# A change to a kernel

A Trainium2 kernel in Tile for eight cores. Each change is traced through the code before it is run; then its result is given, and at the end why.

## The inputs

From the reference program:

~~~python
kernel_name = 'mk_macaron_d1_jaxref_r2_1cf9a4'
~~~

The reference program's inputs, by name, type and shape, before any split over the cores:

~~~text
L0_attn_x: bfloat16 [4, 2048, 512]
L0_attn_ln_w: bfloat16 [512]
L0_attn_ln_b: bfloat16 [512]
L0_attn_W_in: bfloat16 [2048, 512]
L0_attn_W_conv: bfloat16 [1024, 4]
L0_attn_b_conv: bfloat16 [1024]
L0_attn_W_xproj: bfloat16 [64, 1024]
L0_attn_W_dt: bfloat16 [1024, 32]
L0_attn_b_dt: bfloat16 [1024]
L0_attn_A_log: bfloat16 [1024, 16]
L0_attn_D_skip: bfloat16 [1024]
L0_attn_W_out: bfloat16 [512, 1024]
L0_ffn_W_r: bfloat16 [512, 512]
L0_ffn_W_k: bfloat16 [512, 512]
L0_ffn_W_v: bfloat16 [512, 512]
L0_ffn_mu_r: bfloat16 [512]
L0_ffn_mu_k: bfloat16 [512]
~~~

## The kernel

This version passes the check below.

~~~python
import numpy as np
import concourse.bass as bass
from concourse import mybir
from concourse.libnrt import (
    PhysicalAddress,
    get_dma_mask_from_physical,
    logical_to_physical_core_id,
)
BF = mybir.dt.bfloat16
F32 = mybir.dt.float32
ALU = mybir.AluOpType
ACT = mybir.ActivationFunctionType
POOL = mybir.EngineType.Pool
SP = mybir.EngineType.SP
P = 128
L = 2048
D = 512
TS = [256, 512, 512, 512, 256]
NCH = len(TS)
OFF = [sum(TS[:c]) for c in range(NCH)]
TM = max(TS)
HM = TM // 2
N = 16
EPS = 1e-5
GRP = 4
NG = N // GRP
def input_shard_spec():
    b = ("core_a", "core_b")
    return {
        "L0_attn_x": (b, None, None),
        "L0_attn_W_conv": ("hbm", None),
        "L0_attn_b_conv": ("hbm",),
        "L0_attn_W_xproj": (None, "hbm"),
        "L0_attn_W_dt": ("hbm", None),
        "L0_attn_b_dt": ("hbm",),
        "L0_attn_A_log": ("hbm", None),
        "L0_attn_D_skip": ("hbm",),
    }
def _narrow(mask, n):
    out = 0
    for i in range(16):
        if mask >> i & 1 and n:
            out |= 1 << i
            n -= 1
    return out
def _phys(logical):
    return logical_to_physical_core_id(logical)
class Arm:
    def __init__(self, arm):
        self.arm = arm
        self.rank = arm.logical % 8
        self.base = arm.logical - self.rank
        self.h = self.rank % 2
        self.b = self.rank // 2
    def phys(self, rank):
        return PhysicalAddress.from_phys(_phys(self.base + rank), node_id=self.arm.node_id_4)
    def mask(self, src, dst, n):
        s, d = _phys(self.base + src), _phys(self.base + dst)
        if s == d:
            return _narrow(0xFFFF, n)
        return _narrow(get_dma_mask_from_physical(s, d), n)
    def dst(self, rank, n):
        pa = self.phys(rank)
        return dict(pid=pa.pnc, routing_id=pa.rid, dma_engine_mask=self.mask(self.rank, rank, n))
def kernel(tc, ins, outs):
    nc = tc.nc
    from contextlib import ExitStack
    with ExitStack() as st:
        K(tc, nc, ins, outs, st).run()
DG = (P + 1) * GRP
NE = 8
AHEAD_A = 5
AHEAD_X = 3
LAG = 5
class K:
    def __init__(self, tc, nc, ins, outs, st):
        self.tc, self.nc, self.ins, self.out, self.st = tc, nc, ins, outs[0], st
        self.x1r, self.fr, self.xts = {}, {}, {}
    def run(self):
        tc, nc, st = self.tc, self.nc, self.st
        self.W = st.enter_context(tc.tile_pool(name="w", bufs=1))
        self.S = st.enter_context(tc.tile_pool(name="s", bufs=2))
        self.PS = st.enter_context(tc.tile_pool(name="ps", bufs=2, space=bass.MemoryType.PSUM))
        self.DR = st.enter_context(tc.tile_pool(name="dr", bufs=2, space=bass.MemoryType.DRAM))
        W = self.W
        self.xn_all = [W.tile([P, 2, 4 * HM], BF, name=f"xn_all{c}") for c in range(2)]
        self.dbl_in = [W.tile([P, TM // P, 64], F32, name=f"dbl_in{c}") for c in range(3)]
        self.y_all = [W.tile([P, 2, 4 * HM], BF, name=f"y_all{c}") for c in range(2)]
        self.halo_in = [W.tile([P, 4], BF, name=f"halo_in{c}") for c in range(NCH + 1)]
        self.obuf = self.DR.tile([8, NCH, P, HM // P, D], BF, name="obuf", bufs=1)
        nc.gpsimd.memset(self.halo_in[0][:], 0.0)
        shared = [t[:] for t in self.xn_all + self.dbl_in + self.y_all + self.halo_in]
        shared.append(self.obuf[:])
        with tc.collective(replica_groups=[list(range(8))], shared_outs=shared, sems=5 * NCH) as cc:
            self.cc = cc
            with tc.manual_schedule():
                self.body()
    def sem(self, kind, c):
        return self.cc.sems["xdyho".index(kind) * NCH + c]
    def wk(self, shape, dtype, name="wk"):
        return self.PS.tile(shape, dtype, name=name, tag="wk", bufs=3)
    def setup(self):
        nc, W, S, ins = self.nc, self.W, self.S, self.ins
        pid = nc.sync.partition_id()
        h = pid % 2
        self.h = h
        self.load_x(0)
        hx = S.tile([P, D], BF, name="hx", tag="xb_b", bufs=2)
        x = ins["L0_attn_x"]
        nc.sync.dma_start(out=hx[0:1, :], in_=x[0][TS[0] // 2 - 1:TS[0] // 2, :])
        def nat(src, shape, eng):
            t = S.tile(shape, BF, name="nat", tag="hh", bufs=4)
            eng.dma_start(out=t[:], in_=src)
            return t
        def sq(key):
            return ins[key][:].rearrange("(j p) c -> p j c", p=P)
        def raw(name, key, n, eng):
            t = W.tile([P, n], BF, name=name + "_b")
            eng.dma_start(out=t[:], in_=ins[key][:].rearrange("(k p) -> p k", p=P))
            return t
        muk_b = raw("muk", "L0_ffn_mu_k", 4, nc.scalar)
        natk = nat(sq("L0_ffn_W_k"), [P, 4, D], nc.scalar)
        mur_b = raw("mur", "L0_ffn_mu_r", 4, nc.scalar)
        natr = nat(sq("L0_ffn_W_r"), [P, 4, D], nc.sync)
        tab = np.zeros((8, P, 1), np.float32)
        for r in range(8):
            tab[r, :, 0] = r % 2
        tab = nc.inline_tensor(tab, name="half_masks")
        hm = W.tile([P, 1], F32, name="hm")
        nc.sync.dma_start(out=hm[:], in_=tab[bass.ds(pid, 1)].squeeze(0))
        for c in range(1, NCH):
            nc.sync.dma_start(out=hx[c:c + 1, :], in_=x[0][bass.ds(h * (TS[c] // 2) + OFF[c] - 1, 1), :])
        lnw_b = raw("lnw", "L0_attn_ln_w", 4, nc.scalar)
        lnb_b = raw("lnb", "L0_attn_ln_b", 4, nc.scalar)
        wcb = W.tile([P, 4, 4], BF, name="wcb")
        nc.scalar.dma_start(out=wcb[:], in_=ins["L0_attn_W_conv"][:].rearrange("(k p) j -> p k j", p=P))
        bconv_b = raw("bconv", "L0_attn_b_conv", 4, nc.scalar)
        natx = S.tile([P, D], BF, name="natx", tag="u", bufs=2)
        wx = ins["L0_attn_W_xproj"]
        nc.sync.dma_start(out=natx[0:32, :], in_=wx[0:32, :])
        nc.sync.dma_start(out=natx[32:48, :], in_=wx[48:64, :])
        nc.sync.dma_start(out=natx[48:64, :], in_=wx[32:48, :])
        natd = W.tile([P, 4, 32], BF, name="natd")
        nc.scalar.dma_start(out=natd[:], in_=ins["L0_attn_W_dt"][:].rearrange("(k p) r -> p k r", p=P))
        alb = W.tile([P, 4, N], BF, name="alb")
        nc.sync.dma_start(out=alb[:], in_=ins["L0_attn_A_log"][:].rearrange("(k p) n -> p k n", p=P))
        bdt_b = raw("bdt", "L0_attn_b_dt", 4, nc.scalar)
        dsk_b = raw("dsk", "L0_attn_D_skip", 4, nc.scalar)
        ident32 = S.tile([P, P], F32, name="ident32", bufs=1, tag="x2")
        nc.gpsimd.memset(ident32[:], 0.0)
        nc.gpsimd.affine_select(out=ident32[:], in_=ident32[:], compare_op=ALU.not_equal, fill=1.0,
                                base=0, pattern=[[-1, P]], channel_multiplier=1)
        self.ident = W.tile([P, P], BF, name="ident")
        nc.gpsimd.tensor_copy(self.ident[:], ident32[:])
        self.state = W.tile([P, 4, N], F32, name="state")
        nc.gpsimd.memset(self.state[:], 0.0)
        self.mhalf = W.tile([P, 2], F32, name="mhalf")
        nc.gpsimd.memset(self.mhalf[:], -0.5)
        self.carry = W.tile([P, 4, 3], BF, name="carry")
        nc.gpsimd.memset(self.carry[:], 0.0)
        xt = self.xts[0]
        nb = TS[0] // 2 // P
        self.xb0 = []
        for i in range(nb):
            self.xb0.append(list(self.norm(xt[:, i, :], "_f"))[1])
        def f32(src, n, name):
            t = W.tile([P, n], F32, name=name)
            nc.vector.tensor_copy(t[:], src[:])
            return t
        def one_minus(src, name):
            t = W.tile([P, 4], F32, name=name)
            nc.vector.tensor_scalar(out=t[:], in0=src[:], scalar1=-1.0, scalar2=1.0, op0=ALU.mult, op1=ALU.add)
            return t
        muk = f32(muk_b, 4, "muk")
        muk1 = one_minus(muk, "muk1")
        mur = f32(mur_b, 4, "mur")
        mur1 = one_minus(mur, "mur1")
        self.nev = 0
        def evac(out, in_, scale=None, eng=None):
            self.nev += 1
            e = eng or ("a" if self.nev % 2 else "v")
            if e == "a":
                if scale is None:
                    nc.scalar.copy(out=out, in_=in_)
                else:
                    nc.scalar.activation(out, in_, ACT.Identity, scale=scale)
            else:
                if scale is None:
                    nc.vector.tensor_copy(out, in_)
                else:
                    nc.vector.tensor_scalar(out=out, in0=in_, scalar1=scale, scalar2=None, op0=ALU.mult)
        def transpose_in(natt, emit):
            for k in range(4):
                ps = self.wk([P, 4 * P], BF)
                for j in range(4):
                    nc.tensor.transpose(out=ps[:, j * P:(j + 1) * P], in_=natt[:, j, k * P:(k + 1) * P],
                                        identity=self.ident[:])
                emit(k, ps)
        self.wrm, self.wrp, self.wkm, self.wkp, self.wv = (
            W.tile([P, 4, D], BF, name=n) for n in ("wrm", "wrp", "wkm", "wkp", "wv"))
        def two(dm, dp, m, m1):
            def emit(k, ps):
                evac(dm[:, k, :], ps[:], m[:, k:k + 1], "a")
                evac(dp[:, k, :], ps[:], m1[:, k:k + 1], "v")
            return emit
        transpose_in(natk, two(self.wkm, self.wkp, muk, muk1))
        natv = nat(sq("L0_ffn_W_v"), [P, 4, D], nc.sync)
        self.halo = W.tile([P, 4, NCH], BF, name="halo")
        xb8 = list(self.norm(hx[0:NCH, :], "_b", NCH))[1]
        ps = self.wk([P, 4, 8], BF)
        for k in range(4):
            nc.tensor.transpose(out=ps[:, k, 0:NCH], in_=xb8[:, k * P:(k + 1) * P], identity=self.ident[:NCH, :NCH])
        nc.vector.tensor_copy(self.halo[:], ps[:, :, 0:NCH])
        nc.vector.tensor_scalar(out=self.halo[:, :, 0], in0=self.halo[:, :, 0], scalar1=hm[:, 0:1], scalar2=None,
                                op0=ALU.mult)
        transpose_in(natr, two(self.wrm, self.wrp, mur, mur1))
        def src_in(z):
            return ins["L0_attn_W_in"][bass.ds(h * D + z * 2 * D, D), :].rearrange("(j p) c -> p j c", p=P)
        nat0 = nat(src_in(0), [P, 4, D], nc.sync)
        transpose_in(natv, lambda k, ps: evac(self.wv[:, k, :], ps[:], 0.25))
        nat1 = nat(src_in(1), [P, 4, D], nc.sync)
        lnw = f32(lnw_b, 4, "lnw")
        self.win = W.tile([P, 4, 2, D], BF, name="win")
        self.bin = W.tile([P, 2, 4], F32, name="bin")
        def rest():
            for z, natt in enumerate((nat0, nat1)):
                bps = self.PS.tile([P, 4], F32, name="bps", tag="yp", bufs=1)
                for k in range(4):
                    ps = self.wk([P, 4 * P], BF)
                    for j in range(4):
                        nc.tensor.transpose(out=ps[:, j * P:(j + 1) * P], in_=natt[:, j, k * P:(k + 1) * P],
                                            identity=self.ident[:])
                    raw_t = S.tile([P, D], BF, name="raww", tag="th_b", bufs=2)
                    nc.scalar.copy(out=raw_t[:], in_=ps[:])
                    nc.gpsimd.tensor_scalar(out=self.win[:, k, z, :], in0=raw_t[:], scalar1=lnw[:, k:k + 1],
                                            scalar2=1.0, op0=ALU.mult, op1=ALU.mult)
                    for j in range(4):
                        nc.tensor.matmul(bps[:, j:j + 1], raw_t[:, j * P:(j + 1) * P], lnb_b[:, k:k + 1],
                                         start=(k == 0 and j == 0), stop=(k == 3), skip_group_check=True)
                    yield
                nc.vector.tensor_copy(self.bin[:, z, :], bps[:])
            wc = f32(wcb[:].rearrange("p k j -> p (k j)"), 16, "wc")
            self.bconv = f32(bconv_b, 4, "bconv")
            self.convd = W.tile([P, 4, 4, P], BF, name="convd")
            for k in range(4):
                for j in range(4):
                    nc.gpsimd.tensor_scalar(out=self.convd[:, k, j, :], in0=self.ident[:],
                                            scalar1=wc[:, 4 * k + j:4 * k + j + 1],
                                            scalar2=1.0, op0=ALU.mult, op1=ALU.mult)
            yield
            self.wx = W.tile([P, 4, 64], BF, name="wx")
            ps = self.wk([P, 4, 64], BF)
            for k in range(4):
                nc.tensor.transpose(out=ps[:, k, :], in_=natx[0:64, k * P:(k + 1) * P], identity=self.ident[:64, :64])
            nc.vector.tensor_copy(self.wx[:], ps[:])
            self.wdt = W.tile([32, 4, P], BF, name="wdt")
            ps = self.wk([32, 4, P], BF)
            for k in range(4):
                nc.tensor.transpose(out=ps[:, k, :], in_=natd[:, k, :], identity=self.ident[:])
            nc.vector.tensor_copy(self.wdt[:], ps[:])
            yield
            self.A = W.tile([P, 4, N], F32, name="A")
            nc.scalar.activation(self.A[:], alb[:], ACT.Exp)
            nc.vector.tensor_scalar(out=self.A[:], in0=self.A[:], scalar1=-1.0, scalar2=None, op0=ALU.mult)
            self.bdt = f32(bdt_b, 4, "bdt")
            dsk = f32(dsk_b, 4, "dsk")
            self.dskd = W.tile([P, 4, P], BF, name="dskd")
            for k in range(4):
                nc.gpsimd.tensor_scalar(out=self.dskd[:, k, :], in0=self.ident[:], scalar1=dsk[:, k:k + 1],
                                        scalar2=1.0, op0=ALU.mult, op1=ALU.mult)
            yield
        return rest()
    def late(self):
        nc, W, S = self.nc, self.W, self.S
        self.wout = W.tile([P, 2, 4, D], BF, name="wout")
        ts = []
        for o in range(2):
            off = self.h * D if o == 0 else (1 - self.h) * D
            t = S.tile([P, 4, D], BF, name="nat", tag=("y", "x2")[o], bufs=1)
            nc.sync.dma_start(out=t[:], in_=self.ins["L0_attn_W_out"][:, bass.ds(off, D)].rearrange(
                "(j p) c -> p j c", p=P))
            ts.append(t)
        zero = S.tile([P, DG], BF, name="zero", tag="th_b", bufs=2)
        nc.gpsimd.memset(zero[:], 0.0)
        self.dz = [self.DR.tile([NG * TM // P, P * DG], BF, name=f"dz{i}", bufs=1) for i in range(2)]
        for i in (1, 0):
            nc.sync.dma_start(out=self.dz[i][:].rearrange("r (t s) -> t r s", s=DG),
                              in_=zero[:].unsqueeze(1).to_broadcast([P, NG * TM // P, DG]))
        for _ in range(4):
            yield
        for o in range(2):
            for k in range(4):
                ps = self.wk([P, D], BF)
                for j in range(4):
                    nc.tensor.transpose(out=ps[:, j * P:(j + 1) * P], in_=ts[o][:, j, k * P:(k + 1) * P],
                                        identity=self.ident[:])
                nc.scalar.copy(out=self.wout[:, o, k, :], in_=ps[:])
                yield
    def load_x(self, c):
        nc, H = self.nc, TS[c] // 2
        xt = self.S.tile([P, HM // P, D], BF, name="xt", tag="xt", bufs=1)
        src = self.ins["L0_attn_x"][0][bass.ds(self.h * H + OFF[c], H), :].rearrange("(i p) d -> p i d", p=P)
        nc.sync.dma_start(out=xt[:, 0:H // P, :], in_=src)
        self.xts[c] = xt
    def stats(self, a, who, p=P):
        nc = self.nc
        bs = self.S.tile([P, 6], F32, name="bs", tag="bs" + who, bufs=2)
        mv = self.S.tile([P, 2], F32, name="mv", tag="mv" + who, bufs=3)
        nc.vector.bn_stats(out=bs[:p, :], in_=a)
        nc.vector.bn_aggr(out=mv[:p, :], in_=bs[:p, :])
        return mv
    def norm(self, a, who, p=P):
        mv = self.stats(a, who, p)
        r = self.S.tile([P, 2], F32, name="rr", tag="rr" + who, bufs=2)
        self.nc.vector.tensor_scalar(out=r[:p, 1:2], in0=mv[:p, 1:2], scalar1=EPS, scalar2=None, op0=ALU.add)
        self.nc.gpsimd.tensor_tensor(out=r[:p, 0:1], in0=r[:p, 1:2], in1=self.mhalf[:p, 0:1], op=ALU.pow)
        yield
        xb = self.S.tile([P, D], BF, name="xb", tag="xb" + who, bufs=2)
        self.nc.vector.tensor_scalar(out=xb[:p, :], in0=a, scalar1=mv[:p, 0:1], scalar2=r[:p, 0:1],
                                     op0=ALU.subtract, op1=ALU.mult)
        yield xb[:p, :]
    def to_channels(self, src, i, dst):
        nc = self.nc
        ps = self.wk([P, 4, P], BF)
        for k in range(4):
            nc.tensor.transpose(out=ps[:, k, :], in_=src[:, k * P:(k + 1) * P], identity=self.ident[:])
        nc.scalar.copy(out=dst[:, :, i * P:(i + 1) * P], in_=ps[:])
    def ffn(self, xnT, H, fast, emit, who):
        nc, S = self.nc, self.S
        nb, mg = H // P, 512 // H
        ka = S.tile([P, 4, HM], BF, name="ka", tag="ka" + who, bufs=1)
        krs = []
        def square(m, kr):
            eng = nc.vector if fast else nc.gpsimd
            eng.tensor_tensor(out=ka[:, m:m + mg, :H], in0=kr, in1=kr, op=ALU.mult)
        for m2 in range(0, 4, mg):
            ps = self.wk([P, mg, H], F32)
            for mi in range(mg):
                m = m2 + mi
                for k in range(4):
                    nc.tensor.matmul(ps[:, mi, :], self.wkm[:, k, m * P:(m + 1) * P], xnT[:, k, 1:H + 1],
                                     start=(k == 0), stop=False)
                for k in range(4):
                    nc.tensor.matmul(ps[:, mi, :], self.wkp[:, k, m * P:(m + 1) * P], xnT[:, k, 0:H],
                                     start=False, stop=(k == 3))
                if mi % (mg // 2) == mg // 2 - 1 and mi < mg - 1:
                    yield "hold"
            kr = S.tile([P, mg * H], BF, name="kr", tag="kr" + who, bufs=1)
            kr = kr[:].rearrange("p (m t) -> p m t", m=mg)
            nc.scalar.activation(kr, ps[:], ACT.Relu)
            yield
            square(m2, kr)
        ths = []
        for i in range(nb):
            ps = self.wk([P, D], F32)
            for k in range(4):
                nc.tensor.matmul(ps[:], xnT[:, k, 1 + i * P:1 + (i + 1) * P], self.wrm[:, k, :],
                                 start=(k == 0), stop=False)
            yield "hold"
            for k in range(4):
                nc.tensor.matmul(ps[:], xnT[:, k, i * P:(i + 1) * P], self.wrp[:, k, :], start=False, stop=(k == 3))
            th = S.tile([P, D], BF, name="th", tag="th" + who, bufs=2)
            nc.scalar.activation(th[:], ps[:], ACT.Tanh, scale=0.5)
            ths.append(th)
            yield
        def block(i):
            ps = self.wk([P, D], F32)
            for k in range(4):
                nc.tensor.matmul(ps[:], ka[:, k, i * P:(i + 1) * P], self.wv[:, k, :], start=(k == 0), stop=(k == 3))
            yield "hold"
            yield "hold"
            g = S.tile([P, D], F32, name="g", tag="g" + who, bufs=2 if who == "_f" else 1)
            nc.vector.scalar_tensor_tensor(out=g[:], in0=ths[i][:], scalar=1.0, in1=ps[:], op0=ALU.add, op1=ALU.mult)
            if not fast:
                yield
            yield from emit(i, g)
        yield from self.stagger([block(i) for i in range(nb)], 2)
    def stagger(self, gens, gap):
        live, step = [], 0
        while gens or live:
            if gens and step % gap == 0:
                live.append(gens.pop(0))
            said = []
            for g in list(live):
                w = next(g, "end")
                if w == "end":
                    live.remove(g)
                else:
                    said.append(w)
            if said or gens:
                yield "hold" if "hold" in said else None
            step += 1
    def front(self, c, rest=None):
        nc, S, tc, cc = self.nc, self.S, self.tc, self.cc
        T = TS[c]
        H, nb, nt = T // 2, T // 2 // P, T // P
        fast = rest is not None
        eng = nc.vector if fast else nc.gpsimd
        xt = self.xts[c]
        xnT = S.tile([P, 4, HM + 1], BF, name="xnT", tag="xnT_f", bufs=1)
        nc.scalar.copy(out=xnT[:, :, 0:1], in_=self.halo[:, :, c:c + 1])
        def start(i):
            if c == 0:
                xb = self.xb0[i]
            else:
                norm = self.norm(xt[:, i, :], "_f")
                next(norm)
                yield
                yield
                yield
                xb = next(norm)
                yield
            self.to_channels(xb, i, xnT[:, :, 1:])
            yield
        yield from self.stagger([start(i) for i in range(nb)], 1)
        x1r = S.tile([P, HM // P, D], BF, name="x1r", tag="x1r", bufs=3)
        self.x1r[c] = x1r
        xs_flat = S.tile([P, 4 * HM], BF, name="xs_own", tag="xs_own", bufs=1)[:, :4 * H]
        xs_own = xs_flat.rearrange("p (k t) -> p k t", k=4)
        def emit(i, g):
            eng.tensor_tensor(out=g[:], in0=g[:], in1=xt[:, i, :], op=ALU.add)
            if not fast:
                yield
                yield
            mv = self.stats(g[:], "_f")
            tq = S.tile([P, 3], F32, name="tq", tag="tq", bufs=2)
            sc = S.tile([P, 6], F32, name="sc", tag="sc", bufs=2)
            nc.vector.tensor_scalar(out=tq[:, 0:1], in0=mv[:, 1:2], scalar1=EPS, scalar2=None, op0=ALU.add)
            nc.vector.reciprocal(out=tq[:, 2:3], in_=tq[:, 0:1])
            nc.vector.tensor_scalar(out=tq[:, 1:2], in0=mv[:, 1:2], scalar1=tq[:, 2:3], scalar2=EPS,
                                    op0=ALU.mult, op1=ALU.add)
            nc.gpsimd.tensor_tensor(out=sc[:, 0:2], in0=tq[:, 0:2], in1=self.mhalf[:, 0:2], op=ALU.pow)
            eng.tensor_tensor(out=sc[:, 3:4], in0=sc[:, 0:1], in1=sc[:, 1:2], op=ALU.mult)
            xb = S.tile([P, D], BF, name="xb", tag="xb_f", bufs=2)
            if fast:
                nc.vector.tensor_scalar(out=xb[:], in0=g[:], scalar1=mv[:, 0:1], scalar2=sc[:, 3:4],
                                        op0=ALU.subtract, op1=ALU.mult)
            nc.gpsimd.tensor_scalar(out=sc[:, 4:5], in0=sc[:, 0:1], scalar1=1.0, scalar2=1.0, op0=ALU.add, op1=ALU.mult)
            nc.gpsimd.tensor_scalar(out=sc[:, 5:6], in0=sc[:, 0:1], scalar1=mv[:, 0:1], scalar2=-1.0,
                                    op0=ALU.mult, op1=ALU.mult)
            if not fast:
                yield
                yield
                yield
                nc.vector.tensor_scalar(out=xb[:], in0=g[:], scalar1=mv[:, 0:1], scalar2=sc[:, 3:4],
                                        op0=ALU.subtract, op1=ALU.mult)
                yield
            self.to_channels(xb, i, xs_own)
            nc.scalar.activation(x1r[:, i, :], g[:], ACT.Identity, scale=sc[:, 4:5], bias=sc[:, 5:6])
            yield
        yield from self.ffn(xnT, H, fast, emit, "_f")
        if c + 1 < NCH:
            self.load_x(c + 1)
        yield
        xf = self.xn_all[c % 2][:, :, :4 * H]
        xa = xf.rearrange("p f (k t) -> p f k t", k=4)
        for arm in tc.SwitchCoreId([POOL], n=128):
            a = Arm(arm)
            for r in (a.rank ^ 1, a.rank):
                cc.remote_dma(xf[:, a.h], xs_flat, remote_sem=self.sem("x", c), **a.dst(r, NE))
        cc.wait_inc(self.sem("x", c), 2 * NE, acquire=[xf])
        if rest is not None:
            for _ in rest:
                pass
        for _ in range(5):
            yield
        xs = S.tile([P, 4, TM + 3], BF, name="xs", tag="xs", bufs=1)
        xc, zs, de, uT = [], [], [], []
        nc.scalar.copy(out=xs[:, :, 0:3], in_=self.carry[:])
        for m in range(4):
            ps = self.wk([P, 2, H], F32)
            for k in range(4):
                nc.tensor.matmul(ps[:], self.win[:, k, 0, m * P:(m + 1) * P], xa[:, :, k, :],
                                 start=(k == 0), stop=(k == 3))
            nc.scalar.activation(xs[:, m, 3:3 + T].rearrange("p (f t) -> p f t", f=2), ps[:], ACT.Identity,
                                 bias=self.bin[:, 0, m:m + 1])
            yield
        nc.scalar.copy(out=self.carry[:], in_=xs[:, :, T:T + 3])
        def batch(mm, act):
            pss = []
            yield "want"
            for m in range(4):
                if m == 3:
                    yield "lock"
                    act(0, pss[0])
                ps = self.wk([P, T], F32)
                mm(m, ps)
                pss.append(ps)
                if m < 2:
                    yield "lock"
            for m in range(1, 4):
                act(m, pss[m])
            yield
        def conv(m, ps):
            for j in range(4):
                nc.tensor.matmul(ps[:], self.convd[:, m, j, :], xs[:, m, j:j + T], start=(j == 0), stop=(j == 3))
        def silu_x(m, ps):
            t = S.tile([P, TM], BF, name="xc", tag="xc", bufs=6)
            nc.scalar.activation(t[:, :T], ps[:], ACT.Silu, bias=self.bconv[:, m:m + 1])
            xc.append(t[:, :T])
        yield from batch(conv, silu_x)
        ps = self.wk([P, nt, 64], F32)
        for tb in range(nt):
            for k in range(4):
                nc.tensor.matmul(ps[:, tb, :], xc[k][:, tb * P:(tb + 1) * P], self.wx[:, k, :],
                                 start=(k == 0), stop=(k == 3))
        mine = S.tile([P, TM // P, 64], F32, name="mine", tag="u", bufs=2)[:, :nt]
        nc.scalar.copy(out=mine, in_=ps[:])
        yield
        yield
        di = self.dbl_in[c % 3][:, :nt]
        for arm in tc.SwitchCoreId([POOL], n=128):
            a = Arm(arm)
            cc.remote_dma(di, mine, remote_sem=self.sem("d", c), **a.dst(a.rank ^ 1, NE))
        cc.wait_inc(self.sem("d", c), NE, acquire=[di])
        def zin(m, ps):
            for k in range(4):
                nc.tensor.matmul(ps[:].rearrange("p (f t) -> p f t", f=2), self.win[:, k, 1, m * P:(m + 1) * P],
                                 xa[:, :, k, :], start=(k == 0), stop=(k == 3))
        def silu_z(m, ps):
            t = S.tile([P, TM], BF, name="zs", tag="zs", bufs=6)
            nc.scalar.activation(t[:, :T], ps[:], ACT.Silu, bias=self.bin[:, 1, m:m + 1])
            zs.append(t[:, :T])
        yield from batch(zin, silu_z)
        yield
        dbl = S.tile([P, TM // P, 64], BF, name="dbl", tag="dbl", bufs=2)
        nc.vector.tensor_tensor(out=dbl[:, :nt], in0=mine, in1=di, op=ALU.add)
        yield
        ps = self.wk([64, nt, P], BF)
        for tb in range(nt):
            nc.tensor.transpose(out=ps[:, tb, :], in_=dbl[:, tb, :], identity=self.ident[:])
        dT = S.tile([P, TM], BF, name="dT", tag="kr_f", bufs=1)[0:48]
        nc.scalar.copy(out=dT[:, :T], in_=ps[0:48].rearrange("r b t -> r (b t)"))
        cd = self.DR.tile([N, TM], BF, name="cd", bufs=2)
        nc.sync.dma_start(out=cd[:, :T], in_=dT[32:48, :T])
        bd, cr = [], []
        if c > 0:
            dz = self.dz[c % 2]
            for tb in range(nt):
                nc.sync.dma_start(out=dz[:].rearrange("(g b) (t s) -> t b g s", g=NG, s=DG)[:, tb, :, 0:GRP],
                                  in_=dbl[:, tb, 48:64].rearrange("p (g n) -> p g n", n=GRP))
        def bc(g):
            t = S.tile([P, TM // P, P, GRP], BF, name="bd", tag="bd", bufs=5)
            if c == 0:
                for tb in range(nt):
                    nc.gpsimd.affine_select(
                        out=t[:, tb],
                        in_=dbl[:, tb, 48 + g * GRP:48 + (g + 1) * GRP].unsqueeze(1).to_broadcast([P, P, GRP]),
                        pattern=[[-1, P], [0, GRP]], compare_op=ALU.is_equal, fill=0.0, base=0, channel_multiplier=1)
            else:
                nb4 = TM // P
                nc.sync.dma_start(out=t[:, :nt].rearrange("p b t n -> p b (t n)"),
                                  in_=dz[g * nb4:g * nb4 + nt, 0:P * P * GRP].rearrange("b (t f) -> t b f", t=P))
            bd.append(t)
            t = S.tile([P, GRP, TM], BF, name="cr", tag="cr", bufs=5)
            nc.sync.dma_start(out=t[:, :, :T], in_=cd[g * GRP:(g + 1) * GRP, :T].partition_broadcast(P))
            cr.append(t)
        self.fr[c] = (xc, zs, de, uT, bd, cr, bc)
        bc(0)
        yield
        def dtp(m, ps):
            nc.tensor.matmul(ps[:], self.wdt[:, m, :], dT[0:32, :T], start=True, stop=True)
        def softplus(m, ps):
            t = S.tile([P, TM], BF, name="de", tag="de", bufs=6)
            nc.scalar.activation(t[:, :T], ps[:], ACT.Softplus, bias=self.bdt[:, m:m + 1])
            de.append(t[:, :T])
        yield from batch(dtp, softplus)
        def turn(m):
            u = S.tile([P, TM], BF, name="u", tag="u", bufs=2)[:, :T]
            nc.vector.tensor_tensor(out=u, in0=de[m], in1=xc[m], op=ALU.mult)
            if m and c == 0:
                bc(m)
            yield
            if not fast:
                yield
            ps = self.wk([P, nt, P], BF)
            for tb in range(nt):
                nc.tensor.transpose(out=ps[:, tb, :], in_=u[:, tb * P:(tb + 1) * P], identity=self.ident[:])
            t = S.tile([P, TM // P, P], BF, name="uT", tag="uT", bufs=6)
            nc.scalar.copy(out=t[:, :nt], in_=ps[:])
            uT.append(t)
            yield
        yield from self.stagger([turn(m) for m in range(4)], 1)
    def scan(self):
        nc, S, tc, cc = self.nc, self.S, self.tc, self.cc
        its = [(c, m, n) for c in range(NCH) for m in range(4) for n in range(N)]
        dA, px, hh, accs, yps, ys = {}, {}, {}, [], {}, {}
        fronts, backs = [], [self.late()]
        def ex(g):
            c, m, n = its[g]
            t = S.tile([P, TM], F32, name="dA", tag="dA", bufs=AHEAD_A + 1)[:, :TS[c]]
            nc.scalar.activation(t, self.fr[c][2][m], ACT.Exp, scale=self.A[:, m, n:n + 1])
            dA[g] = t
        def dbx(g):
            c, m, n = its[g]
            uT, bd = self.fr[c][3:5]
            t = self.PS.tile([P, TM], F32, name="px", tag="px", bufs=4)[:, :TS[c]]
            for tb in range(TS[c] // P):
                nc.tensor.matmul(t[:, tb * P:(tb + 1) * P], uT[m][:, tb, :], bd[n // GRP][:, tb, :, n % GRP],
                                 start=True, stop=True)
            px[g] = t
        def acc(g):
            c, m, n = its[g]
            xc, zs = self.fr[c][0:2]
            if n == 0:
                yps[c, m] = self.PS.tile([P, TM], F32, name="yp", tag="yp", bufs=1)[:, :TS[c]]
                nc.tensor.matmul(yps[c, m], self.dskd[:, m, :], xc[m], start=True, stop=False)
            nc.tensor.matmul(yps[c, m], self.ident[:], hh[g][:, n % GRP, :], start=False, stop=(n == N - 1))
        def gate(c, m):
            H = TS[c] // 2
            if m == 0:
                ys[c] = S.tile([P, 2, 4 * HM], BF, name="y", tag="y", bufs=1)[:, :, :4 * H]
            nc.vector.tensor_tensor(out=ys[c][:, :, m * H:(m + 1) * H], in0=yps[c, m].rearrange("p (f t) -> p f t", f=2),
                                    in1=self.fr[c][1][m].rearrange("p (f t) -> p f t", f=2), op=ALU.mult)
        def swap(c):
            H = TS[c] // 2
            ya, y = self.y_all[c % 2][:, :, :4 * H], ys[c]
            for arm in tc.SwitchCoreId([POOL], n=128):
                a = Arm(arm)
                cc.remote_dma(ya[:, 1], y[:, 1 - a.h], remote_sem=self.sem("y", c), **a.dst(a.rank ^ 1, NE))
                cc.remote_dma(ya[:, 0], y[:, a.h], remote_sem=self.sem("y", c), **a.dst(a.rank, NE))
            cc.wait_inc(self.sem("y", c), 2 * NE, acquire=[ya])
        said = {id(fronts): None, id(backs): None}
        def run(gens):
            other = backs if gens is fronts else fronts
            if said[id(other)] == "lock":
                return False
            if said[id(gens)] == "want" and said[id(other)] == "hold":
                return False
            while gens:
                said[id(gens)] = next(gens[0], "end")
                if said[id(gens)] != "end":
                    return True
                gens.pop(0)
            said[id(gens)] = None
            return False
        def flush(gens):
            other = backs if gens is fronts else fronts
            while gens:
                if not run(gens) and gens:
                    run(other)
        tasks = []
        def due(g, f):
            tasks.append((g, f))
        def do_tasks(g):
            while True:
                ready = [t for t in tasks if t[0] <= g]
                if not ready:
                    return
                t = min(ready, key=lambda t: t[0])
                tasks.remove(t)
                t[1]()
        total = len(its)
        for g in range(AHEAD_A):
            ex(g)
        for g in range(AHEAD_X):
            dbx(g)
        for g in range(total):
            c, m, n = its[g]
            i = g % (4 * N)
            if i == 0 and c + 1 < NCH:
                fronts.append(self.front(c + 1))
            if i == 4 * N - AHEAD_A - 1:
                flush(fronts)
            if g + AHEAD_A < total:
                ex(g + AHEAD_A)
            if g + AHEAD_X < total:
                dbx(g + AHEAD_X)
            if n % GRP == 0:
                hh[g] = S.tile([P, GRP * TM], BF, name="hh", tag="hh", bufs=4)[:, :GRP * TS[c]].rearrange(
                    "p (j t) -> p j t", j=GRP)
            else:
                hh[g] = hh[g - 1]
            nc.vector.tensor_tensor_scan(out=hh[g][:, n % GRP, :], data0=dA.pop(g), data1=px.pop(g),
                                         initial=self.state[:, m, n:n + 1], op0=ALU.mult, op1=ALU.add)
            if n % GRP == GRP - 1:
                q = n // GRP
                if c + 1 < NCH:
                    nc.vector.tensor_copy(self.state[:, m, q * GRP:(q + 1) * GRP], hh[g][:, :, TS[c] - 1])
                nc.gpsimd.tensor_tensor(out=hh[g], in0=hh[g], in1=self.fr[c][5][q][:, :, :TS[c]], op=ALU.mult)
                for j in range(GRP):
                    due(g + LAG + (j if q else 3 + j // 2), lambda k=g - GRP + 1 + j: acc(k))
                if m == 3 and q and c + 1 < NCH:
                    due(max(g + 1, g - i + 4 * N - AHEAD_A), lambda c=c, q=q: self.fr[c + 1][6](q))
                if n == N - 1:
                    due(g + LAG + GRP + 1, lambda c=c, m=m: gate(c, m))
                    if m == 3:
                        def send(c=c):
                            swap(c)
                            if c + 1 < NCH:
                                backs.append(self.wait(4))
                                backs.append(self.back(c))
                        due(g + LAG + GRP + 3, send)
            do_tasks(g)
            run(fronts)
            if i % 8 == 7:
                run(fronts)
            if i % 2 == 0 or c == NCH - 1:
                run(backs)
        do_tasks(1 << 30)
        flush(backs)
        for _ in self.back(NCH - 1, True):
            pass
    def wait(self, n):
        for _ in range(n):
            yield
    def back(self, c, fast=False):
        nc, S, tc, cc = self.nc, self.S, self.tc, self.cc
        T = TS[c]
        H, nb = T // 2, T // 2 // P
        eng = nc.vector if fast else nc.gpsimd
        ya = self.y_all[c % 2][:, :, :4 * H].rearrange("p o (k t) -> p o k t", k=4)
        x1r = self.x1r.pop(c)
        xnT = S.tile([P, 4, HM + 1], BF, name="xnT", tag="xnT_b", bufs=1)
        x2 = S.tile([P, HM // P, D], F32, name="x2", tag="x2", bufs=1)
        for i in range(nb):
            ps = self.wk([P, D], F32)
            for o in range(2):
                for k in range(4):
                    nc.tensor.matmul(ps[:], ya[:, o, k, i * P:(i + 1) * P], self.wout[:, o, k, :],
                                     start=(o + k == 0), stop=(o + k == 4))
                if o == 0:
                    yield "hold"
            yield "hold"
            nc.vector.tensor_tensor(out=x2[:, i, :], in0=ps[:], in1=x1r[:, i, :], op=ALU.add)
        def start(i):
            norm = self.norm(x2[:, i, :], "_b")
            next(norm)
            if not fast:
                yield
                yield
            xb = next(norm)
            if not fast:
                yield
            self.to_channels(xb, i, xnT[:, :, 1:])
            yield
        yield from self.stagger([start(i) for i in range(nb)], 1)
        last = S.tile([P, 4], BF, name="last", tag="last", bufs=2)
        nc.scalar.copy(out=last[:], in_=xnT[:, :, H])
        yield
        hi = self.halo_in[c]
        for arm in tc.SwitchCoreId([POOL], n=128):
            a = Arm(arm)
            to = c if a.h == 0 else c + 1
            if to < NCH:
                cc.remote_dma(self.halo_in[to][:], last[:], remote_sem=self.sem("h", to), **a.dst(a.rank ^ 1, 4))
            if a.h == 1 or c > 0:
                cc.wait_inc(self.sem("h", c), 4, acquire=[hi[:]])
        for _ in range(4):
            yield
        nc.scalar.copy(out=xnT[:, :, 0], in_=hi[:])
        ot = S.tile([P, HM // P, D], BF, name="ot", tag="ot", bufs=1)
        def emit(i, g):
            eng.tensor_tensor(out=ot[:, i, :], in0=g[:], in1=x2[:, i, :], op=ALU.add)
            yield
        yield from self.ffn(xnT, H, fast, emit, "_b")
        yield
        ob = self.obuf
        for arm in tc.SwitchCoreId([POOL], n=128):
            a = Arm(arm)
            cc.remote_dma(ob[a.rank, c][:, :nb], ot[:, :nb], remote_sem=self.sem("o", c), **a.dst(0, NE))
        if not fast:
            for _ in range(6):
                yield
        for arm in tc.SwitchCoreId([POOL, SP], n=128):
            a = Arm(arm)
            if a.rank == 0:
                cc.wait_inc(self.sem("o", c), 8 * NE, acquire=[ob[:, c]])
                for r in range(8):
                    t0 = OFF[c] + (r % 2) * H
                    dst = self.out[r // 2, t0:t0 + H, :]
                    nc.sync.dma_start(out=dst.rearrange("(i p) d -> p i d", p=P), in_=ob[r, c][:, :nb])
        yield
    def body(self):
        rest = self.setup()
        for _ in self.front(0, rest):
            pass
        self.scan()
~~~

## The check

Each version is built for the chip and then run in the instruction-level simulator with its race detector on. The run must end, and the outputs must be finite and agree with the reference within bounds. A version can fail by a data race, a semaphore race, a deadlock, NaN or inf, wrong values, a read of memory that it has not written, or a refusal by the build. The simulator fills memory that was never written with NaN and refuses most reads of bytes that still belong to an earlier tile. Tile gives a tile its slot at its first write; tiles of one tag take their slots in the order in which the code first writes them, while other ready work may be reordered; a deadlock over slots is found when the kernel is built.

## Change 1, to the kernel above

~~~diff
--- before.py
+++ after.py
@@ -71,7 +71,7 @@
 NE = 8
 AHEAD_A = 5
 AHEAD_X = 3
-LAG = 5
+LAG = 6
 class K:
     def __init__(self, tc, nc, ins, outs, st):
         self.tc, self.nc, self.ins, self.out, self.st = tc, nc, ins, outs[0], st
@@ -162,7 +162,7 @@
         nb = TS[0] // 2 // P
         self.xb0 = []
         for i in range(nb):
-            self.xb0.append(list(self.norm(xt[:, i, :], "_f"))[1])
+            self.xb0.append(list(self.norm(xt[:, i, :], "_f", fast=True))[2])
         def f32(src, n, name):
             t = W.tile([P, n], F32, name=name)
             nc.vector.tensor_copy(t[:], src[:])
@@ -206,7 +206,7 @@
         transpose_in(natk, two(self.wkm, self.wkp, muk, muk1))
         natv = nat(sq("L0_ffn_W_v"), [P, 4, D], nc.sync)
         self.halo = W.tile([P, 4, NCH], BF, name="halo")
-        xb8 = list(self.norm(hx[0:NCH, :], "_b", NCH))[1]
+        xb8 = list(self.norm(hx[0:NCH, :], "_b", NCH, True))[2]
         ps = self.wk([P, 4, 8], BF)
         for k in range(4):
             nc.tensor.transpose(out=ps[:, k, 0:NCH], in_=xb8[:, k * P:(k + 1) * P], identity=self.ident[:NCH, :NCH])
@@ -309,15 +309,24 @@
         nc.vector.bn_stats(out=bs[:p, :], in_=a)
         nc.vector.bn_aggr(out=mv[:p, :], in_=bs[:p, :])
         return mv
-    def norm(self, a, who, p=P):
+    def norm(self, a, who, p=P, fast=False):
+        nc = self.nc
         mv = self.stats(a, who, p)
-        r = self.S.tile([P, 2], F32, name="rr", tag="rr" + who, bufs=2)
-        self.nc.vector.tensor_scalar(out=r[:p, 1:2], in0=mv[:p, 1:2], scalar1=EPS, scalar2=None, op0=ALU.add)
-        self.nc.gpsimd.tensor_tensor(out=r[:p, 0:1], in0=r[:p, 1:2], in1=self.mhalf[:p, 0:1], op=ALU.pow)
-        yield
+        r = self.S.tile([P, 3], F32, name="rr", tag="rr" + who, bufs=2)
+        eng = nc.vector if fast else nc.gpsimd
+        yield
+        eng.tensor_scalar(out=r[:p, 1:2], in0=mv[:p, 1:2], scalar1=EPS, scalar2=1.0, op0=ALU.add, op1=ALU.mult)
+        nc.gpsimd.tensor_tensor(out=r[:p, 0:1], in0=r[:p, 1:2], in1=self.mhalf[:p, 0:1], op=ALU.pow)
         xb = self.S.tile([P, D], BF, name="xb", tag="xb" + who, bufs=2)
-        self.nc.vector.tensor_scalar(out=xb[:p, :], in0=a, scalar1=mv[:p, 0:1], scalar2=r[:p, 0:1],
-                                     op0=ALU.subtract, op1=ALU.mult)
+        if not fast:
+            eng.tensor_scalar(out=r[:p, 2:3], in0=r[:p, 0:1], scalar1=mv[:p, 0:1], scalar2=-1.0,
+                              op0=ALU.mult, op1=ALU.mult)
+        yield
+        if fast:
+            nc.vector.tensor_scalar(out=xb[:p, :], in0=a, scalar1=mv[:p, 0:1], scalar2=r[:p, 0:1],
+                                    op0=ALU.subtract, op1=ALU.mult)
+        else:
+            nc.scalar.activation(xb[:p, :], a, ACT.Identity, scale=r[:p, 0:1], bias=r[:p, 2:3])
         yield xb[:p, :]
     def to_channels(self, src, i, dst):
         nc = self.nc
@@ -369,12 +378,14 @@
                 nc.tensor.matmul(ps[:], ka[:, k, i * P:(i + 1) * P], self.wv[:, k, :], start=(k == 0), stop=(k == 3))
             yield "hold"
             yield "hold"
+            if not fast:
+                yield "hold"
             g = S.tile([P, D], F32, name="g", tag="g" + who, bufs=2 if who == "_f" else 1)
             nc.vector.scalar_tensor_tensor(out=g[:], in0=ths[i][:], scalar=1.0, in1=ps[:], op0=ALU.add, op1=ALU.mult)
             if not fast:
                 yield
             yield from emit(i, g)
-        yield from self.stagger([block(i) for i in range(nb)], 2)
+        yield from self.stagger([block(i) for i in range(nb)], 3)
     def stagger(self, gens, gap):
         live, step = [], 0
         while gens or live:
@@ -406,8 +417,9 @@
                 norm = self.norm(xt[:, i, :], "_f")
                 next(norm)
                 yield
-                yield
-                yield
+                next(norm)
+                for _ in range(5):
+                    yield
                 xb = next(norm)
                 yield
             self.to_channels(xb, i, xnT[:, :, 1:])
@@ -420,30 +432,34 @@
         def emit(i, g):
             eng.tensor_tensor(out=g[:], in0=g[:], in1=xt[:, i, :], op=ALU.add)
             if not fast:
-                yield
-                yield
+                for _ in range(4):
+                    yield
             mv = self.stats(g[:], "_f")
-            tq = S.tile([P, 3], F32, name="tq", tag="tq", bufs=2)
-            sc = S.tile([P, 6], F32, name="sc", tag="sc", bufs=2)
-            nc.vector.tensor_scalar(out=tq[:, 0:1], in0=mv[:, 1:2], scalar1=EPS, scalar2=None, op0=ALU.add)
-            nc.vector.reciprocal(out=tq[:, 2:3], in_=tq[:, 0:1])
-            nc.vector.tensor_scalar(out=tq[:, 1:2], in0=mv[:, 1:2], scalar1=tq[:, 2:3], scalar2=EPS,
-                                    op0=ALU.mult, op1=ALU.add)
-            nc.gpsimd.tensor_tensor(out=sc[:, 0:2], in0=tq[:, 0:2], in1=self.mhalf[:, 0:2], op=ALU.pow)
-            eng.tensor_tensor(out=sc[:, 3:4], in0=sc[:, 0:1], in1=sc[:, 1:2], op=ALU.mult)
+            if not fast:
+                yield
+            sc = S.tile([P, 8], F32, name="sc", tag="sc", bufs=2)
             xb = S.tile([P, D], BF, name="xb", tag="xb_f", bufs=2)
+            ts, pool = eng.tensor_scalar, nc.gpsimd
+            def power(o, i_):
+                pool.tensor_tensor(out=sc[:, o:o + 1], in0=sc[:, i_:i_ + 1], in1=self.mhalf[:, 0:1], op=ALU.pow)
+            ts(out=sc[:, 6:7], in0=mv[:, 1:2], scalar1=EPS, scalar2=1.0, op0=ALU.add, op1=ALU.mult)
+            power(0, 6)
+            ts(out=sc[:, 1:2], in0=mv[:, 1:2], scalar1=sc[:, 0:1], scalar2=sc[:, 0:1], op0=ALU.mult, op1=ALU.mult)
+            ts(out=sc[:, 7:8], in0=sc[:, 1:2], scalar1=EPS, scalar2=1.0, op0=ALU.add, op1=ALU.mult)
+            power(2, 7)
+            eng.tensor_tensor(out=sc[:, 3:4], in0=sc[:, 0:1], in1=sc[:, 2:3], op=ALU.mult)
             if fast:
                 nc.vector.tensor_scalar(out=xb[:], in0=g[:], scalar1=mv[:, 0:1], scalar2=sc[:, 3:4],
                                         op0=ALU.subtract, op1=ALU.mult)
-            nc.gpsimd.tensor_scalar(out=sc[:, 4:5], in0=sc[:, 0:1], scalar1=1.0, scalar2=1.0, op0=ALU.add, op1=ALU.mult)
-            nc.gpsimd.tensor_scalar(out=sc[:, 5:6], in0=sc[:, 0:1], scalar1=mv[:, 0:1], scalar2=-1.0,
-                                    op0=ALU.mult, op1=ALU.mult)
+            else:
+                ts(out=sc[:, 6:7], in0=sc[:, 3:4], scalar1=mv[:, 0:1], scalar2=-1.0, op0=ALU.mult, op1=ALU.mult)
+            pool.tensor_scalar(out=sc[:, 4:5], in0=sc[:, 0:1], scalar1=1.0, scalar2=1.0, op0=ALU.add, op1=ALU.mult)
+            pool.tensor_scalar(out=sc[:, 5:6], in0=sc[:, 0:1], scalar1=mv[:, 0:1], scalar2=-1.0,
+                               op0=ALU.mult, op1=ALU.mult)
             if not fast:
-                yield
-                yield
-                yield
-                nc.vector.tensor_scalar(out=xb[:], in0=g[:], scalar1=mv[:, 0:1], scalar2=sc[:, 3:4],
-                                        op0=ALU.subtract, op1=ALU.mult)
+                for _ in range(5):
+                    yield
+                nc.scalar.activation(xb[:], g[:], ACT.Identity, scale=sc[:, 3:4], bias=sc[:, 6:7])
                 yield
             self.to_channels(xb, i, xs_own)
             nc.scalar.activation(x1r[:, i, :], g[:], ACT.Identity, scale=sc[:, 4:5], bias=sc[:, 5:6])
@@ -566,6 +582,8 @@
             de.append(t[:, :T])
         yield from batch(dtp, softplus)
         def turn(m):
+            if not fast and m == 0:
+                yield
             u = S.tile([P, TM], BF, name="u", tag="u", bufs=2)[:, :T]
             nc.vector.tensor_tensor(out=u, in0=de[m], in1=xc[m], op=ALU.mult)
             if m and c == 0:
@@ -661,6 +679,7 @@
             if i == 0 and c + 1 < NCH:
                 fronts.append(self.front(c + 1))
             if i == 4 * N - AHEAD_A - 1:
+                print('STEP', c, self.fi, len(fronts))
                 flush(fronts)
             if g + AHEAD_A < total:
                 ex(g + AHEAD_A)
@@ -672,11 +691,11 @@
             else:
                 hh[g] = hh[g - 1]
             nc.vector.tensor_tensor_scan(out=hh[g][:, n % GRP, :], data0=dA.pop(g), data1=px.pop(g),
-                                         initial=self.state[:, m, n:n + 1], op0=ALU.mult, op1=ALU.add)
+                                         initial=self.state[:, m, n:n + 1] if c else 0.0, op0=ALU.mult, op1=ALU.add)
             if n % GRP == GRP - 1:
                 q = n // GRP
                 if c + 1 < NCH:
-                    nc.vector.tensor_copy(self.state[:, m, q * GRP:(q + 1) * GRP], hh[g][:, :, TS[c] - 1])
+                    nc.gpsimd.tensor_copy(self.state[:, m, q * GRP:(q + 1) * GRP], hh[g][:, :, TS[c] - 1])
                 nc.gpsimd.tensor_tensor(out=hh[g], in0=hh[g], in1=self.fr[c][5][q][:, :, :TS[c]], op=ALU.mult)
                 for j in range(GRP):
                     due(g + LAG + (j if q else 3 + j // 2), lambda k=g - GRP + 1 + j: acc(k))
@@ -692,9 +711,11 @@
                                 backs.append(self.back(c))
                         due(g + LAG + GRP + 3, send)
             do_tasks(g)
+            if fronts: self.fi = i
             run(fronts)
-            if i % 8 == 7:
-                run(fronts)
+            if i % 4 == 3:
+                if fronts: self.fi = i
+            run(fronts)
             if i % 2 == 0 or c == NCH - 1:
                 run(backs)
         do_tasks(1 << 30)
@@ -724,11 +745,14 @@
             yield "hold"
             nc.vector.tensor_tensor(out=x2[:, i, :], in0=ps[:], in1=x1r[:, i, :], op=ALU.add)
         def start(i):
-            norm = self.norm(x2[:, i, :], "_b")
+            norm = self.norm(x2[:, i, :], "_b", fast=fast)
             next(norm)
             if not fast:
                 yield
-                yield
+            next(norm)
+            if not fast:
+                for _ in range(3):
+                    yield
             xb = next(norm)
             if not fast:
                 yield
~~~

### Trace

1. Hunks in order.
- `LAG` goes 5 to 6, which moves every `due` for `acc`, `gate` and `send`.
- `norm` gains `fast`, a third yield, `rr` widened to three columns, and a ScalarE form of `xb`. Callers in `setup` take index 2.
- `block` gains a third "hold", and its stagger gap goes 2 to 3.
- `start` in `front` has more yields.
- `emit` is rewritten around `sc` [P, 8], and `tq` is dropped.
- `turn` gains a yield for m == 0.
- `scan` gains a print reading `self.fi`, a 0.0 initial for c == 0, and a Pool state copy.
- The second `run(fronts)` leaves its `if` and is called on every trip.
- `start` in `back` is re-spaced.

2. Do the new indices in `norm` hold? Its yields are: after stats, after the power, then `yield xb[:p, :]`. `list(...)[2]` is the third, so the index is right. Both other callers do three `next(norm)`. For the non-fast form, `r[:, 2:3]` = rstd·mean·(-1) is written on Pool before `activation(... bias=r[:p, 2:3])`, so the result is (a-mean)·rstd. It is finite, with SBUF operands only. Closed by `bias=r[:p, 2:3]`.

3. Does `emit` read an unwritten column of `sc`? Column 6 = var+EPS; 0 = its power -0.5; 1 = var·c0·c0; 7 = c1+EPS; 2 = power of 7; 3 = c0·c2. Then 6 is rewritten as -mean·c3, and 4 and 5 follow. Each is written before it is read, and the value matches the old `reciprocal` route. Pool touches no PSUM, since `g`, `mv` and `sc` are in SBUF.

4. Is `self.fi` set before the print? At g = 0, i = 0, `fronts.append(self.front(1))` has run, so `if fronts: self.fi = i` sets it. The print is reached at i = 64-5-1 = 58, after that. At c = 4 the name persists. No AttributeError.

5. Is the state still right? For c == 0 the old initial was the zero memset, so 0.0 is equal. The Pool copy reads `hh[g][:, :, TS[c]-1]` ahead of the in-place Pool multiply. All cores work on their own partitions, and Tile puts the dependency to the next chunk's scan. Closed.

6. How fast does `front` advance now? The lines are `run(fronts)`, then `if i % 4 == 3: if fronts: self.fi = i`, then `run(fronts)` at loop level. That is two calls on every trip, against 9 in 8 trips before. Call n falls at i = (n-1)//2 unless `run` refuses. For c = 0 `backs` holds `late()`, whose yields are all None, so `said` for backs is never "lock" or "hold" and no call of front(1) is refused.

7. Count of yields for front(1): T = 512, H = 256, nb = 2, mg = 2.
- `start`: 1+5+1+1 = 8 yields, two generators at gap 1: 9.
- `ffn`: two per m2 (4), two per i in `ths` (4), running total 17.
- `block`: 3 holds + 1 + 4 + 1 + 5 + 1 + 1 = 16, two at gap 3: 19, total 36.
- After `load_x`: 37. Five yields: 42. Four `xs` yields: 46.
- Conv `batch`: want 47, lock 48, 49, 50. Call 51 issues `act(0)`, the fourth matmul and `silu_x` 1 to 3.

Call 51 is the first call at i = 25. Call 52, also at i = 25, issues the `xproj` matmuls.

8. Which `xc` slots does call 51 need? The tag has `bufs=6`. front(0) wrote tiles 0 to 3 and front(1) writes 4 to 7. Tiles 4 and 5 take the free slots. Tile 6 needs xc[0][0], and tile 7 needs one more release. Tiles 4 and 5 are still to be read by `xproj` and `turn`, so that release must come from xc[0][1]. xc[0][0] is last read by acc(0,0,0), due at 3+6+3 = 12, already issued. xc[0][1] is last read by `nc.tensor.matmul(yps[c, m], self.dskd[:, m, :], xc[m], ...)` in acc(0,1,0). That is queued at g = 19 with j = 0 and q = 0, so it is due at 19+6+3 = 28.

9. Does the order close a cycle? TensorE, in the code's order under `tc.manual_schedule()`: at i = 25 call 52 issues `nc.tensor.matmul(ps[:, tb, :], xc[k][...], self.wx...)` for k = 0 to 3. At i = 28 comes acc(0,1,0). The `xproj` matmul with k = 3 reads tile 7, written by `silu_x(3)` on ScalarE. `silu_x(3)` needs the slot of xc[0][1], so it waits for acc(0,1,0). acc(0,1,0) stands behind `xproj` on TensorE, where the tensor-engine page of the Trainium skill says matmuls start in program order. So xproj → silu_x(3) → acc(0,1,0) → xproj is a cycle.

10. Did the earlier version avoid it? Its count: `start` 6, `ffn` 8+12 → 26, then 27, 32, 36, and the `silu_x` call is 41. At nine calls per eight trips that is about i = 36. acc(0,1,0) was due at 27. The release was issued before the writer, so the disagreement is caused by the doubled pace (and by `LAG` adding one).

11. Is there a second cycle? `zs` also has `bufs=6`. Call 54 is "want", 55 to 57 locks, and call 58 at i = 28 issues `silu_z(3)`. It needs zs[0][1], released by gate(0,1), due at 31+6+4+1 = 42. That gate needs acc(0,1,15), due at 31+6+3 = 40, on TensorE. Behind `silu_z(3)` on ScalarE stands the `dT` copy (call 61), and `dtp` at i = 31 on TensorE reads `dT`. TensorE then stops ahead of i = 40: again a cycle.

12. `de`: softplus 3 is in call 66, at i = 32. It needs de[0][1], last read by ex(31), issued at i = 26. This one is in order and closes.

13. Could reordering remove the cycles? The `xc` cycle needs TensorE to pass a later matmul ahead of a blocked one. The printed lines enter `tc.manual_schedule()`, whose body is not shown. The pacing constants rest on a fixed order, so the cycle most likely stands.

14. Weighing: the arithmetic of `norm`, `emit` and the state is sound, and no race or unwritten read appears. The dedented `run(fronts)` makes front(1) ask for its fourth `xc` slot at i = 25, before acc(0,1,0) at i = 28, with the `xproj` matmul between them on TensorE. The forecast is a deadlock over slots, found when the kernel is built, with the `zs` tag as a second instance.

Verdict before the run: it deadlocks (chance of passing: 8 in 100).

### Result

The version deadlocked.

~~~text
concourse.bass_interp.DeadlockException: Deadlock detected!
Tile xc_1844 (needed by I-1845, InstActivation from kernel.py::515) is waiting for a slot of tag 'xc' (without tag= or offset=, a tile's tag is its name) of pool 's' (bufs=6); all of that tag's slots are held by xc_1833, xc_1840, xc_1842, xc_851, xc_853, xc_855.
If the tiles on a line above must be live at the same time, raise bufs= for their tag or give some of them another tag.
Core 0, ins I-1850, InstMatmult from kernel.py::521 deadlocked waiting for instruction I-1845, InstActivation from kernel.py::515 to complete in instruction I-1850
Core 0, ins I-1851, InstMatmult from kernel.py::521 deadlocked waiting for instruction I-1850, InstMatmult from kernel.py::521 to start in instruction I-1851
Core 0, ins I-1852, InstMatmult from kernel.py::521 deadlocked waiting for instruction I-1851, InstMatmult from kernel.py::521 to start in instruction I-1852
Core 0, ins I-1854, InstMatmult from kernel.py::521 deadlocked waiting for instruction I-1845, InstActivation from kernel.py::515 to complete in instruction I-1854
Core 0, ins I-1855, InstMatmult from kernel.py::521 deadlocked waiting for instruction I-1850, InstMatmult from /opt
~~~

## Trying a fix

Steps 8 and 9 found it: xc_1844 is front(1)'s fourth tile, xc_851 is the xc[0][1] still held, and the matmuls at line 521 wait for I-1845. The message is cut. The dedented second `run(fronts)` must return under `if i % 4 == 3:`, which also cures step 11's `zs` case.

~~~diff
--- before.py
+++ after.py
@@ -716,5 +716,5 @@
             if i % 4 == 3:
                 if fronts: self.fi = i
-            run(fronts)
+                run(fronts)
             if i % 2 == 0 or c == NCH - 1:
                 run(backs)
~~~

Five calls in four trips put call 51 at i = 40, after acc(0,1,0) at 28, and call 58 at i = 46, after the gate at 42. By trip 57 there are 72 calls, so the flush finds little left. The shorter front(4) reaches `silu_z` at about i = 39, but acc(3,1,15) at 40 and the gate at 42 need nothing queued behind it. The remaining risk is `u2`, now written before the transposes of `u0`. Chance of passing: 84 in 100.

The patched version passed the check.

The run confirms that the second `run(fronts)` belongs under `if i % 4 == 3:`; the patched version was not run on a chip. The patch cures the fault and adds no extra order. It gives up the second call on three trips in four, and keeps the rest of the change. The message prints no tile indices, so reading xc_851 as xc[0][1] is an inference. That `zs` alone would deadlock, and the trip numbers for front(4), were not tested separately.

## Why change 1 failed

The case turns on TensorE keeping its matmuls in the code's order under `tc.manual_schedule()`: a matmul that waits for a new tile also stops the later matmul whose completion would free that tile's slot. Before the change, nine calls in eight trips put the `xc` release ahead of the writer that needed it.

On a chip. The build stops while the instructions are being ordered, so no program exists and nothing reaches a chip.

The trace in hindsight. The forecast was right. Steps 6 to 9 decided it, and their counts hold. The `LAG` change that step 10 names beside the pace is not needed for the fault: at 5 the read would be due at 27, still after i = 25. Step 13 rested on the unseen body of `tc.manual_schedule()`; the deadlock settles that the cycle stands. Step 11's `zs` cycle was not run by itself. The patched version does not have it for front(1): call 58 falls at i = 46, after the gate at 42.

To carry over. When a change alters how often an interleaved generator is advanced, or how many yields it has, count the trip at which it asks for a slot of a limited tag and compare it with the trip that issues the last reader of the tile it displaces. An earlier request is a fault only where that reader, or something that it needs, is queued behind work that waits for the new tile, directly or through another engine.
